# A change to a kernel

A Trainium2 kernel in raw Bass. Each change is traced through the code before it is run; then its result is given, and at the end why.

## The inputs

From the reference program:

~~~python
kernel_name = 'mk_macaron_d1_jaxref_r8_4f13b4'
~~~

The reference program's inputs, by name, type and shape:

~~~text
L0_attn_x: float32 [4, 1024, 128]
L0_attn_Wq: float32 [128, 128]
L0_attn_Wk: float32 [128, 128]
L0_attn_Wv: float32 [128, 128]
L0_attn_Wo: float32 [128, 128]
L0_attn_gamma: float32 [128]
L0_attn_beta: float32 [128]
L0_attn_Wg1: float32 [128, 8]
L0_attn_Wg2: float32 [8, 128]
L0_ffn_Wr: float32 [8, 128]
L0_ffn_br: float32 [8]
L0_ffn_W1: float32 [8, 512, 128]
L0_ffn_b1: float32 [8, 512]
L0_ffn_W2: float32 [8, 128, 512]
L0_ffn_b2: float32 [8, 128]
~~~

## The kernel

This version passes the check below. Parts that the changes do not touch are left out, as marked.

~~~python
from collections import namedtuple
from contextlib import ExitStack
import numpy as np
import concourse.bass as bass
from concourse import mybir
F32 = mybir.dt.float32
BF16 = mybir.dt.bfloat16
I32 = mybir.dt.int32
ALU = mybir.AluOpType
ACT = mybir.ActivationFunctionType
AX_X = mybir.AxisListType.X
P = 128
BATCH, SEQ, D = 4, 1024, 128
STEPS = SEQ // P
TOKEN_TILES = BATCH * STEPS
EXPERTS, FF = 8, 512
FB = FF // P
GROUPS = 2
GROUP_STEPS = STEPS // GROUPS
GROUP_TILES = TOKEN_TILES // GROUPS
SLOT_TILES = GROUP_TILES + EXPERTS - 1
LAYER_TILES = GROUPS * SLOT_TILES
# ... lines 23 to 25 left out
HEADS = 16
HD = D // HEADS
PAIRS = HEADS // 2
UH = HD * HD
UW = HEADS * UH
# ... lines 31 to 44 left out
SLOT_BUFS = 4
ROLL = 2 * SLOT_BUFS
BIAS_W = FF + D
def step(k, it=0):
    return Step(2 * it + k, it + k // 2, k % 2)
def slot(k, it=0):
    return Slot(ROLL * it + k, ROLL // SLOT_BUFS * it + k // SLOT_BUFS, k % SLOT_BUFS, k % 2)
def wait(eng, sem, value):
    if isinstance(value, int) and value <= 0:
        return
    eng.wait_ge(sem, value)
def rolled(eng, body, first, loop_from, loop_to, end, by=2, edge=lambda: None):
# ... lines 57 to 67 stand in the diff
    def __init__(self, eng, owner, most):
        self.eng, self.owner, self.most, self.regs = eng, owner, most, {}
    def forget(self):
# ... lines 71 to 77 left out
        self.eng, self.sem, self.k = eng, sem, 0
# ... lines 79 to 82 left out
def build(nc, x, w1t, bias, w2t, wrt, br, wqkv, wg1t, wg2, wo, gamma, beta, decay, const, out):
    with ExitStack() as ctx:
# ... lines 85 to 88 left out
        def sem(name):
            return ctx.enter_context(nc.semaphore(name))
# ... lines 91 to 93 left out
        res = sb("res", [P, TOKEN_TILES * D])
        normed = sb("normed", [P, TOKEN_TILES * D])
        w1_sb = sb("w1_sb", [P, EXPERTS * FF])
        w2_sb = sb("w2_sb", [P, EXPERTS * FF])
        biases = sb("biases", [P, EXPERTS * BIAS_W])
# ... lines 99 to 107 left out
        gb_sb = sb("gb_sb", [P, 2])
        upper_bf = sb("upper_bf", [P, P], BF16)
        ones_bf = sb("ones_bf", [P, P], BF16)
        xn = [sb(f"xn{i}", [P, BATCH * D]) for i in range(2)]
        xnT = [sb(f"xnT{i}", [P, BATCH * P]) for i in range(2)]
        rn = [sb(f"rn{i}", [P, BATCH * D]) for i in range(2)]
        rnT = [sb(f"rnT{i}", [P, BATCH * P]) for i in range(2)]
        qkv = [sb(f"qkv{i}", [P, BATCH * 3 * D]) for i in range(2)]
        gateT = [sb(f"gateT{i}", [P, BATCH * P]) for i in range(2)]
        outer_all = sb("outer_all", [P, 2 * BATCH * UW])
        outer = [outer_all[:, i * BATCH * UW:(i + 1) * BATCH * UW] for i in range(2)]
        zeros = outer_all[:, 0:SLOT_TILES * D]
        slot_y = outer_all[:, 0:LAYER_TILES * D]
# ... lines 121 to 124 left out
        o_all = sb("o_all", [P, BATCH * D])
        o_n = sb("o_n", [P, BATCH * D])
        o_nT = sb("o_nT", [P, BATCH * P])
        o_gT = sb("o_gT", [P, BATCH * P])
        carry = sb("carry", [P, BATCH * D])
# ... lines 130 to 137 stand in the diff
        total = sb("total", [P, GROUP_TILES * EXPERTS])
        upto = sb("upto", [P, GROUP_TILES * EXPERTS])
        place = sb("place", [P, GROUP_TILES * EXPERTS])
        pick = place
# ... lines 142 to 153 left out
        AHEAD, OUTPUT, ROUTED = 0, BATCH, 2 * BATCH
# ... lines 155 to 159 left out
        bank = [pb(f"bank{i}") for i in range(8)]
# ... lines 161 to 163 left out
        ident = cst("ident")
        per_batch = lambda ap, w=D: ap.rearrange("p (b d) -> p b d", b=BATCH)
        of_step = lambda t, s, w=BATCH * D: t[:, bass.ds(s.n * w, w)]
# ... lines 167 to 174 left out
        rn_done, rnT_ready, rnT_copied, rows_kept = sem("rn_done"), sem("rnT_ready"), sem("rnT_copied"), sem("rows_kept")
        logits_ready, logits_added = sem("logits_ready"), sem("logits_added")
        logits_added0 = [sem(f"logits_added0_{g}") for g in range(GROUPS)]
        ln_chain0 = [sem(f"ln_chain0_{g}") for g in range(GROUPS)]
        route_chain, onehot_ready, counts_ready, counts_read, slots_known, owners_known = (
            by_unit("route_chain"), by_unit("onehot_ready"), by_unit("counts_ready"), by_unit("counts_read"),
            by_unit("slots_known"), by_unit("owners_known"))
        rows_sorted, tokens_sorted, tokens_loaded = by_unit("rows_sorted"), by_unit("tokens_sorted"), by_unit("tokens_loaded")
        fetched = [sem(f"fetched{c}") for c in range(STEPS)]
        slot_loaded = [[sem(f"slot_loaded{l}_{b}") for b in range(SLOT_BUFS)] for l in range(LAYERS)]
        slotT_ready, slotT_copied, up_done, b1_added, hT_ready, hT_copied, down_done, b2_added = (
# ... lines 186 to 189 left out
        ln_chain, ln_ready, xn_done, xnT_ready, xnT_copied = (
            sem("ln_chain"), sem("ln_ready"), sem("xn_done"), sem("xnT_ready"), sem("xnT_copied"))
        qkv_ready, qkv_done, gate_ready, gate_done = sem("qkv_ready"), sem("qkv_done"), sem("gate_ready"), sem("gate_done")
        outer_done, kd_done, qT_ready, qdT_done = sem("outer_done"), sem("kd_done"), sem("qT_ready"), sem("qdT_done")
        state_ready, qS_done, o_in_done = sem("state_ready"), sem("qS_done"), sem("o_in_done")
        inter_ready, o_done, delta_ready, delta_masked, carry_done = (
            sem("inter_ready"), sem("o_done"), sem("delta_ready"), sem("delta_masked"), sem("carry_done"))
        on_done, onT_ready, onT_copied, gated, wo_ready, res_done = (
# ... lines 198 to 210 stand in the diff
            x_v = x.rearrange("(b c p) d -> p c b d", b=BATCH, p=P)
            out_v = out.rearrange("(b c p) d -> p c b d", b=BATCH, p=P)
            res_v = res[:, :].rearrange("p (c b d) -> p c b d", c=STEPS, b=BATCH)
            for c in range(STEPS):
                sp.dma_start(res_v[:, c], x_v[:, c]).then_inc(x_loaded[c], 16)
            sp.wait_ge(zeroed, 1)
# ... lines 217 to 220 left out
            for g in range(GROUPS):
                sp.dma_start(slot_tokens[g].rearrange("(p t) o -> p (t o)", p=P),
                             token_of[:, 0:SLOT_TILES]).then_inc(tokens_cleared, 16)
            AHEAD_LOADS = 5
            def experts(l):
                def load(s, g):
                    wait(sp, slotT_ready[l], s.n - SLOT_BUFS + 1)
                    sp.dma_start(slot_x[s.buf], slots_in[g][bass.ds((s.n - g * SLOT_TILES) * P, P), :]).then_inc(slot_loaded[l][s.buf], 16)
                def store(t, g):
# ... lines 230 to 259 stand in the diff
        @block.gpsimd
        def _(pool):
            pool.memset(zeros, 0.0).then_inc(zeroed, 1)
            pool.memset(token_of[:, :], NO_TOKEN).then_inc(no_token, 1)
            pool.memset(carry[:, :], 0.0).then_inc(carry_done, 1)
            def sort_rows(u):
                pool.wait_ge(rows_kept, u * GROUP_STEPS + GROUP_STEPS)
# ... lines 267 to 269 left out
                for t in range(GROUP_TILES):
                    at = (u % GROUPS * GROUP_TILES + t) * D
# ... lines 272 to 274 left out
            def sort_tokens(u):
                pool.wait_ge(token_ready, 1)
                pool.wait_ge(tokens_cleared, 16 * GROUPS)
                for t in range(GROUP_TILES):
                    at = u % GROUPS * GROUP_TILES + t
                    pool.indirect_dma_start(
                        slot_tokens[u % GROUPS], bass.IndirectOffsetOnAxis(ap=slot_of[u][:, t:t + 1], axis=0),
                        token[:, at:at + 1], None).then_inc(tokens_sorted[u], 16)
            def fetch(g, first, end):
                pool.wait_ge(y_stored[g], 16 * SLOT_TILES)
                for t in range(first, end):
                    at = (g * GROUP_TILES + t) * D
                    pool.indirect_dma_start(
# ... lines 288 to 297 stand in the diff
                        None, bounds_check=BATCH * SEQ - 1, oob_is_err=False,
                        compute_op=ALU.add).then_inc(y_scattered, 16)
            def decay_keys(n):
                pool.wait_ge(qkv_done, BATCH * (n + 1))
                wait(pool, delta_ready, n - 1)
# ... lines 303 to 305 left out
            def update_carry(n):
                pool.wait_ge(carry_done, n + 1)
                pool.tensor_tensor(carry_aged[:, :], carry[:, :], cst("decay_c").to_broadcast([P, BATCH * D]),
                                   ALU.mult).then_inc(carry_aged_done, 1)
                pool.wait_ge(carry_aged_done, n + 1)
                pool.wait_ge(delta_masked, n + 1)
                pool.tensor_tensor(carry[:, :], carry_aged[:, :], carry_new[:, :], ALU.add).then_inc(carry_done, 1)
            def outer_products(n):
                par = n % 2
# ... lines 315 to 330 stand in the diff
            share = GROUP_TILES // 4
            for n in range(STEPS):
                if n == 0:
                    pool.wait_ge(y_stored[1], 16 * SLOT_TILES)
# ... lines 335 to 338 left out
                    update_carry(n - 1)
                if n + 1 < STEPS:
# ... lines 341 to 350 stand in the diff
            act.dma_start(wr_sb[:, :], wrt).then_inc(router_loaded, 16)
            act.dma_start(br_sb[:, :], br.partition_broadcast(P)).then_inc(router_loaded, 16)
            act.wait_ge(x_loaded[GROUP_STEPS - 1], 16)
            act.dma_start(w1_sb[:, :], w1t).then_inc(expert_w_loaded, 16)
            act.dma_start(biases[:, :], bias.partition_broadcast(P)).then_inc(expert_w_loaded, 16)
# ... lines 356 to 361 left out
            def normalise(dst, src, par, col, done):
                for b in range(BATCH):
                    nc.scalar.activation(dst[:, b * D:(b + 1) * D], src(b), ACT.Identity,
                                         bias=shift[par][:, col + b:col + b + 1],
                                         scale=rstd[par][:, col + b:col + b + 1]).then_inc(done, 1)
            res_tile = lambda s: lambda b: res[:, bass.ds(s.n * BATCH * D + b * D, D)]
            def route_copy(r, par, src):
                act.wait_ge(rnT_ready, r + 1)
                wait(act, logits_ready, r - 1)
                nc.scalar.activation(rnT[par][:, :], src[:, :], ACT.Copy).then_inc(rnT_copied, 1)
            def expert_pass(l):
# ... lines 373 to 395 stand in the diff
                    act.wait_ge(qkv_ready, BATCH * s.n + b + 1)
                    nc.scalar.activation(qkv[s.par][:, b * 3 * D:(b + 1) * 3 * D], bank[3 + b % 2][:, 0:3 * D],
                                         ACT.Silu).then_inc(qkv_done, 1)
            def gate_tanh(s):
# ... lines 400 to 432 stand in the diff
                    at = slice((r * BATCH + b) * D, (r * BATCH + b + 1) * D)
                    last = nc.scalar.activation(normed[:, at], res[:, at], ACT.Identity, bias=shift[1][:, t:t + 1],
                                                scale=rstd[1][:, t:t + 1])
                last.then_inc(rows_kept, 1)
            for r in range(GROUP_STEPS):
                route_copy(r, r % 2, bank[r % 2])
            act.wait_ge(ln_chain0[1], SMALL + 2)
# ... lines 440 to 453 left out
        def _(dve):
            def tile_stats(col, src, tiles=BATCH):
                for b in range(tiles):
                    last = nc.vector.bn_stats(st[:, col + b, :], src(b))
                return last
# ... lines 459 to 505 left out
            def add_router_bias(at, src, tiles, added):
                n = tiles * EXPERTS
                nc.vector.tensor_tensor(
                    logits[:, bass.ds(at, n)].rearrange("p (b e) -> p b e", e=EXPERTS),
                    src[:, 0:n].rearrange("p (b e) -> p b e", e=EXPERTS),
                    br_sb[:, :].unsqueeze(1).to_broadcast([P, tiles, EXPERTS]), ALU.add).then_inc(added, 1)
# ... lines 512 to 516 left out
            def route_choose(u):
# ... lines 518 to 526 left out
                chain.link(nc.vector.tensor_tensor(pk, pk, cst("prefer").unsqueeze(1).to_broadcast(
                    [P, GROUP_TILES, EXPERTS]), ALU.mult))
                chain.link(nc.vector.tensor_reduce(best[:, :], pk, AX_X, ALU.max))
                chain.link(nc.vector.tensor_tensor(as_tile(onehot), pk, spread(best), ALU.is_equal))
# ... lines 531 to 538 stand in the diff
                chain.link(nc.vector.tensor_tensor_scan(upto[:, :], cst("not_first"), total[:, :], 0.0, ALU.mult, ALU.add))
                chain.link(nc.vector.tensor_scalar(tiles_e[:, :], by_expert(upto)[:, :, GROUP_TILES - 1], P / 2 - 0.5,
                                                   1.0 / P, ALU.add, ALU.mult))
                chain.link(nc.vector.tensor_scalar(tiles_e[:, :], tiles_e[:, :], ROUND, -ROUND, ALU.add, ALU.add))
                chain.link(nc.vector.tensor_tensor_scan(ends_e[:, :], cst("ones")[:, 0:EXPERTS], tiles_e[:, :], 0.0,
                                                        ALU.mult, ALU.add))
            def route_place(u):
                chain = chains[u]
                nc.vector.tensor_tensor(base_e[:, :], ends_e[:, :], tiles_e[:, :], ALU.subtract)
                chain.link(nc.vector.tensor_tensor(place[:, :], place[:, :], upto[:, :], ALU.add))
                chain.link(nc.vector.tensor_tensor(place[:, :], place[:, :], total[:, :], ALU.subtract))
                chain.link(nc.vector.scalar_tensor_tensor(out=by_expert(place), in0=base_e[:, :].unsqueeze(2).to_broadcast(
                    [P, EXPERTS, GROUP_TILES]), scalar=float(P), in1=by_expert(place), op0=ALU.mult, op1=ALU.add))
                chain.link(nc.vector.tensor_tensor(place[:, :], place[:, :], onehot[:, :], ALU.mult))
                chain.link(nc.vector.tensor_reduce(slot_of_f[:, :], as_tile(place), AX_X, ALU.add))
                nc.vector.tensor_copy(slot_of[u][:, :], slot_of_f[:, :]).then_inc(slots_known[u], 1)
            def route_owners(u):
# ... lines 556 to 564 left out
                nc.vector.tensor_scalar(owner[u // GROUPS][:, g * SLOT_TILES:(g + 1) * SLOT_TILES], owner_f[:, :], float(FF), None,
                                        ALU.mult).then_inc(owners_known[u], 1)
            def route(u):
                for part in (route_choose, route_read_counts, route_count, route_place, route_owners):
                    part(u)
            def expert_pass(l):
                experts = Experts(dve, owner_bias[l], (EXPERTS - 1) * BIAS_W)
# ... lines 572 to 599 stand in the diff
            def front(s):
                dve.wait_ge(qT_ready, s.n + 1)
                wait(dve, inter_ready, s.n - 1)
                nc.vector.tensor_tensor(per_batch(qdT[s.par][:, :]), per_batch(bank[5][:, :]),
                                        cst("decay_q").unsqueeze(1).to_broadcast([P, BATCH, P]),
                                        ALU.mult).then_inc(qdT_done, 1)
# ... lines 606 to 634 left out
            def gate(s):
                dve.wait_ge(onT_copied, s.n + 1)
                dve.wait_ge(gate_done, s.n + 1)
                wait(dve, wo_ready, s.n)
                nc.vector.scalar_tensor_tensor(out=o_gT[:, :], in0=gateT[s.par][:, :], scalar=1.0, in1=o_nT[:, :],
                                               op0=ALU.add, op1=ALU.mult).then_inc(gated, 1)
            def residual(s):
# ... lines 642 to 693 stand in the diff
            dve.wait_ge(router_loaded, 32)
            nc.vector.tensor_copy(token[:, :], cst("token")).then_inc(token_ready, 1)
# ... lines 696 to 698 left out
            for g in range(GROUPS):
                dve.wait_ge(logits_ready, (g + 1) * GROUP_STEPS)
                add_router_bias(g * GROUP_TILES * EXPERTS, bank[4 + g], GROUP_TILES, logits_added0[g])
                route(g)
            dve.wait_ge(expert_w_loaded, 48)
            b2_ = biases[:, :].rearrange("p (e w) -> p e w", e=EXPERTS)[:, :, FF:BIAS_W]
            nc.vector.tensor_scalar(b2_, b2_, 0.5, None, ALU.mult).then_inc(b2_halved, 1)
            dve.wait_ge(b2_halved, 1)
            dve.wait_ge(slots_cleared, 16 * GROUPS)
# ... lines 708 to 713 stand in the diff
        @block.tensor
        def _(pe):
            mm = nc.tensor.matmul
            def transpose4(dst, src, done):
                for b in range(BATCH):
                    last = nc.tensor.transpose(dst[:, b * P:(b + 1) * P], src(b), ident)
                last.then_inc(done, 1)
            def route_product(r, par, dst, at):
                pe.wait_ge(rnT_copied, r + 1)
                for b in range(BATCH):
                    last = mm(dst[:, at + b * EXPERTS:at + (b + 1) * EXPERTS], rnT[par][:, b * P:(b + 1) * P], wr_sb[:, :],
                              start=True, stop=True)
                last.then_inc(logits_ready, 1)
# ... lines 727 to 757 stand in the diff
                    if 0 <= k < LAYER_TILES:
# ... lines 759 to 782 stand in the diff
                pe.wait_ge(xnT_copied, s.n + 1)
                wait(pe, qkv_done, BATCH * s.n + b - 1)
                if b == 0:
                    wait(pe, onT_copied, s.n - 2)
                if b == 1:
                    wait(pe, logits_added, s.n - 4)
                mm(bank[3 + b % 2][:, 0:3 * D], xnT[s.par][:, b * P:(b + 1) * P], wqkv_sb[:, :],
                   start=True, stop=True).then_inc(qkv_ready, 1)
            def gate_product(s):
# ... lines 792 to 798 stand in the diff
                    u = outer[s.par][:, :].rearrange("p (b w) -> p b w", b=BATCH)[:, :, (2 * h + a) * UH:(2 * h + a + 1) * UH]
                    to = bank[h % 3][:, :].rearrange("p (b a w) -> p b a w", b=BATCH, a=2)[:, :, a, :]
                    last = mm(to, decay_sb[:, (2 * h + a) * P:(2 * h + a + 1) * P], u, start=True, stop=True)
                last.then_inc(state_ready, 1)
            def inter_product(s):
                pe.wait_ge(qdT_done, s.n + 1)
                pe.wait_ge(carry_done, s.n + 1)
                wait(pe, res_done, s.n - 1)
                for b in range(BATCH):
                    last = mm(bank[7][:, b * D:(b + 1) * D], qdT[s.par][:, b * P:(b + 1) * P], carry[:, b * D:(b + 1) * D],
# ... lines 809 to 820 left out
            def out_transpose(s):
                pe.wait_ge(on_done, BATCH * (s.n + 1))
                wait(pe, onT_copied, s.n)
                transpose4(bank[3], lambda b: o_n[:, b * D:(b + 1) * D], onT_ready)
            def out_product(s):
                pe.wait_ge(gated, s.n + 1)
                pe.wait_ge(o_done, min(s.n + 2, STEPS))
                for b in range(BATCH):
                    last = mm(bank[7][:, b * D:(b + 1) * D], o_gT[:, b * P:(b + 1) * P], wo_sb[:, :], start=True, stop=True)
                last.then_inc(wo_ready, 1)
            def route_transpose(s):
                pe.wait_ge(rn_done, BATCH * (s.n + 1))
                wait(pe, logits_added, s.n)
                transpose4(bank[4], lambda b: rn[s.par][:, b * D:(b + 1) * D], rnT_ready)
# ... lines 835 to 864 left out
            for g in range(GROUPS):
                for k in range(GROUP_STEPS + 1):
                    r = g * GROUP_STEPS + k
                    if k < GROUP_STEPS:
                        pe.wait_ge(rows_kept, r + 1)
                        wait(pe, rnT_copied, r - 1)
                        transpose4(bank[r % 2], lambda b: normed[:, (r * BATCH + b) * D:(r * BATCH + b + 1) * D], rnT_ready)
                    if k >= 1:
                        route_product(r - 1, (r - 1) % 2, bank[4 + g], (k - 1) * BATCH * EXPERTS)
                if g == 0:
                    pe.wait_ge(bf_ready, 1)
# ... lines 876 to 889 stand in the diff
                    route_counts(2)
                    pe.wait_ge(counts_read[2], 1)
            expert_pass(1)
def head_slopes():
    start = 2.0 ** (-2.0 ** (-(np.log2(HEADS) - 3)))
# ... lines 895 to 946 left out
~~~

## The check

Each version is built for the chip and then run in the instruction-level simulator with its race detector on. The run must end, and the outputs must be finite and agree with the reference within bounds. A version can fail by a data race, a semaphore race, a deadlock, NaN or inf, wrong values, a read of memory that it has not written, or a refusal by the build. The simulator fills memory that was never written with NaN and refuses most reads of bytes that still belong to an earlier tile.

## Change 1, to the kernel above

~~~diff
--- before.py
+++ after.py
@@ -57,11 +57,12 @@
     rounds = (loop_to - loop_from) // by
     for k in range(first, loop_from):
         body(k)
-    with eng.Fori(0, rounds) as it:
+    if rounds:
+        with eng.Fori(0, rounds) as it:
+            edge()
+            for k in range(loop_from, loop_from + by):
+                body(k, it)
         edge()
-        for k in range(loop_from, loop_from + by):
-            body(k, it)
-    edge()
     for k in range(loop_from + rounds * by, end):
         body(k)
 class Experts:
@@ -130,8 +131,8 @@
         carry_new = sb("carry_new", [P, BATCH * D])
         carry_aged = sb("carry_aged", [P, BATCH * D])
         h_pre, h_T = kd, qdT
-        slot_x = [o_all[:, i * D:(i + 1) * D] for i in range(SLOT_BUFS)]
-        slotT = [o_n[:, i * D:(i + 1) * D] for i in range(2)]
+        slot_x = [carry_aged[:, i * D:(i + 1) * D] for i in range(SLOT_BUFS)]
+        slotT = [carry_new[:, i * D:(i + 1) * D] for i in range(2)]
         logits = sb("logits", [P, TOKEN_TILES * EXPERTS])
         onehot = sb("onehot", [P, GROUP_TILES * EXPERTS])
         onehot_bf = sb("onehot_bf", [P, GROUP_TILES * EXPERTS], BF16)
@@ -198,13 +199,28 @@
             sem("on_done"), sem("onT_ready"), sem("onT_copied"), sem("gated"),
             sem("wo_ready"), sem("res_done"))
         b2_halved, carry_aged_done = sem("b2_halved"), sem("carry_aged_done")
-        counts = lambda u: bank[6] if u == 2 else bank[7]
-        COUNTS_AT = 2
-        TURNS = range(-2, STEPS + 3)
+        first_outer_done = sem("first_outer_done")
+        TURNS = range(-1, STEPS)
+        ln_turn = lambda k: max(k + 1, 0)
+        LAST_RES_AT = 4
+        EARLY_SCATTERS = 8
         ROUTE_TURN = GROUP_STEPS - 1 + 3
-        FIRST_ROLL, SECOND_ROLL = 2 * SLOT_BUFS, SLOT_TILES - 3
-        PASS_EDGES = (FIRST_ROLL, FIRST_ROLL + ROLL, SECOND_ROLL, SECOND_ROLL + ROLL, LAYER_TILES - (LAYER_TILES - 1 - SECOND_ROLL) % ROLL - 1)
+        slotT_bank, up_bank, hT_bank, down_bank = bank[0], bank[1], bank[2], bank[5]
+        counts_bank = bank[6]
+        SECOND_ROLL = SLOT_TILES - 3
+        FIRST_ROLL = [2 * SLOT_BUFS, SECOND_ROLL]
+        ROLL_END = SECOND_ROLL + (LAYER_TILES - 1 - SECOND_ROLL) // ROLL * ROLL
+        pass_edges = lambda l: ([FIRST_ROLL[l] + ROLL] if l == 0 else []) + [FIRST_ROLL[l], SECOND_ROLL, SECOND_ROLL + ROLL, ROLL_END]
         SMALL = 11
+        def outer_product(eng, n, half, b):
+            w = HEADS // 2
+            at = b * 3 * D + half * w * HD
+            k_ = qkv[n % 2][:, at + D:at + D + w * HD].unsqueeze(2).to_broadcast([P, w * HD, HD])
+            v_ = (qkv[n % 2][:, at + 2 * D:at + 2 * D + w * HD].rearrange("p (h e) -> p h e", e=HD)
+                  .unsqueeze(2).to_broadcast([P, w, HD, HD]))
+            u_ = outer[n % 2][:, b * UW + half * w * UH:b * UW + (half + 1) * w * UH]
+            return eng.tensor_tensor(u_.rearrange("p (h d e) -> p h d e", d=HD, e=HD),
+                                     k_.rearrange("p (h d) e -> p h d e", d=HD), v_, ALU.mult)
         block = ctx.enter_context(nc.Block())
         @block.sync
         def _(sp):
@@ -230,30 +246,36 @@
                     sp.wait_ge(b2_added[l], t + 1)
                     sp.dma_start(slots_out[g][bass.ds((t - g * SLOT_TILES) * P, P), :],
                                  slot_y[:, bass.ds(t * D, D)]).then_inc(y_stored[g], 16)
-                def move(k, it=0):
-                    if k + AHEAD_LOADS < LAYER_TILES:
-                        load(slot(k + AHEAD_LOADS, it), int(k + AHEAD_LOADS >= SLOT_TILES))
-                    if l == 0:
-                        if k >= 0:
-                            store(slot(k, it).n, int(k >= SLOT_TILES))
                 def load_tokens(g):
                     u = GROUPS * l + g
                     sp.wait_ge(tokens_sorted[u], 16 * GROUP_TILES)
                     sp.dma_start(token_of[:, g * SLOT_TILES:(g + 1) * SLOT_TILES],
                                  slot_tokens[g].rearrange("(t p) o -> p (t o)", p=P),
                                  allow_slow_non_contiguous=True).then_inc(tokens_loaded[u], 16)
+                def move(k, it=0):
+                    if l == 1 and k == LAST_RES_AT:
+                        store_res(STEPS - 2)
+                        store_res(STEPS - 1)
+                        load_tokens(0)
+                    if k + AHEAD_LOADS < LAYER_TILES:
+                        load(slot(k + AHEAD_LOADS, it), int(k + AHEAD_LOADS >= SLOT_TILES))
+                    if l == 0:
+                        if k >= 0:
+                            store(slot(k, it).n, int(k >= SLOT_TILES))
                 sp.wait_ge(rows_sorted[GROUPS * l], 16 * GROUP_TILES)
-                rolled(sp, move, -AHEAD_LOADS, SLOT_BUFS, SLOT_TILES - AHEAD_LOADS, SLOT_TILES - AHEAD_LOADS, by=ROLL)
+                rolled(sp, move, -AHEAD_LOADS, SLOT_BUFS if l == 0 else SLOT_TILES - AHEAD_LOADS, SLOT_TILES - AHEAD_LOADS,
+                       SLOT_TILES - AHEAD_LOADS, by=ROLL)
                 sp.wait_ge(rows_sorted[GROUPS * l + 1], 16 * GROUP_TILES)
+                rolled(sp, move, SLOT_TILES - AHEAD_LOADS, SLOT_TILES, LAYER_TILES - AHEAD_LOADS, LAYER_TILES, by=ROLL)
                 if l == 1:
-                    for g in range(GROUPS):
-                        load_tokens(g)
-                rolled(sp, move, SLOT_TILES - AHEAD_LOADS, SLOT_TILES, LAYER_TILES - AHEAD_LOADS, LAYER_TILES, by=ROLL)
+                    load_tokens(1)
             experts(0)
-            for c in range(STEPS):
+            def store_res(c):
                 sp.wait_ge(res_done, c + 1)
                 sp.dma_start(out_v[:, c], res_v[:, c]).then_inc(res_stored, 16)
-            sp.wait_ge(on_done, BATCH * STEPS)
+            for c in range(STEPS - 2):
+                store_res(c)
+            sp.wait_ge(carry_done, STEPS)
             experts(1)
             sp.wait_ge(res_stored, 16 * STEPS)
             sp.wait_ge(y_scattered, 16 * LAYER_TILES)
@@ -288,10 +310,10 @@
                         res[:, at:at + D], None, slots_out[g],
                         bass.IndirectOffsetOnAxis(ap=slot_of[g][:, t:t + 1], axis=0),
                         compute_op=ALU.add).then_inc(fetched[g * GROUP_STEPS + t // BATCH], 16)
-            def scatter(g):
+            def scatter(g, first, end):
                 pool.wait_ge(res_stored, 16 * STEPS)
                 pool.wait_ge(tokens_loaded[GROUPS + g], 16)
-                for t in range(g * SLOT_TILES, (g + 1) * SLOT_TILES):
+                for t in range(first, end):
                     pool.wait_ge(b2_added[1], t + 1)
                     pool.indirect_dma_start(
                         out, bass.IndirectOffsetOnAxis(ap=token_of[:, t:t + 1], axis=0), slot_y[:, t * D:(t + 1) * D],
@@ -315,16 +337,10 @@
                 pool.wait_ge(qkv_done, BATCH * (n + 1))
                 wait(pool, state_ready, PAIRS * (n - 1))
                 for h in range(2):
-                    for b in range(BATCH):
-                        w = HEADS // 2
-                        at = b * 3 * D + h * w * HD
-                        k_ = qkv[par][:, at + D:at + D + w * HD].unsqueeze(2).to_broadcast([P, w * HD, HD])
-                        v_ = (qkv[par][:, at + 2 * D:at + 2 * D + w * HD].rearrange("p (h e) -> p h e", e=HD)
-                              .unsqueeze(2).to_broadcast([P, w, HD, HD]))
-                        u_ = outer[par][:, b * UW + h * w * UH:b * UW + (h + 1) * w * UH]
-                        last = pool.tensor_tensor(u_.rearrange("p (h d e) -> p h d e", d=HD, e=HD),
-                                                  k_.rearrange("p (h d) e -> p h d e", d=HD), v_, ALU.mult)
-                    last.then_inc(outer_done, 1)
+                    if n > 0 or h > 0:
+                        for b in range(BATCH):
+                            last = outer_product(pool, n, h, b)
+                        last.then_inc(outer_done, 1)
             sort_rows(0)
             sort_rows(1)
             fetch(0, 0, GROUP_TILES)
@@ -341,10 +357,11 @@
                     decay_keys(n)
             sort_rows(2)
             sort_tokens(2)
+            scatter(0, 0, EARLY_SCATTERS)
             sort_rows(3)
             sort_tokens(3)
-            for g in range(GROUPS):
-                scatter(g)
+            scatter(0, EARLY_SCATTERS, SLOT_TILES)
+            scatter(1, SLOT_TILES, LAYER_TILES)
         @block.scalar
         def _(act):
             act.dma_start(const_sb[:, :], const).then_inc(const_loaded, 16)
@@ -373,23 +390,34 @@
                 def slotT_copy(t, par):
                     act.wait_ge(slotT_ready[l], t + 1)
                     wait(act, up_done[l], t - 1)
-                    nc.scalar.activation(slotT[par], bank[par][:, 0:P], ACT.Copy).then_inc(slotT_copied[l], 1)
+                    nc.scalar.activation(slotT[par], slotT_bank[:, 0:P], ACT.Copy).then_inc(slotT_copied[l], 1)
                 def relu_copy(t, par):
                     act.wait_ge(hT_ready[l], t + 1)
                     wait(act, down_done[l], t - 1)
-                    nc.scalar.activation(h_T[par][:, :], bank[4 + par][:, :], ACT.Relu).then_inc(hT_copied[l], 1)
+                    nc.scalar.activation(h_T[par][:, :], hT_bank[:, :], ACT.Relu).then_inc(hT_copied[l], 1)
+                between = ({LAYER_TILES: first_ahead} if l == 0 else {
+                    1: lambda: route_copy(STEPS + 5, 1, bank[4]), 2: lambda: normalise_output(8),
+                    3: lambda: output_copy(8), 4: lambda: normalise_routed(8), 5: lambda: keep_rows(8),
+                    6: lambda: route_copy(STEPS + 6, 0, bank[4]), 9: lambda: normalise_routed(9),
+                    10: lambda: keep_rows(9), 11: lambda: route_copy(STEPS + 7, 1, bank[4])})
                 def copies(k, it=0):
+                    if k in between:
+                        between[k]()
                     if k < LAYER_TILES:
                         slotT_copy(2 * it + k, k % 2)
                     if k >= 2:
                         relu_copy(2 * it + k - 2, k % 2)
-                rolled(act, copies, 0, 4, LAYER_TILES, LAYER_TILES + 2)
+                if l == 1:
+                    act.wait_ge(carry_done, STEPS)
+                rolled(act, copies, 0, 4 if l == 0 else 12, LAYER_TILES, LAYER_TILES + 2)
             def attn_front(s):
                 act.wait_ge(xnT_ready, s.n + 1)
                 wait(act, gate_ready, s.n - 1)
                 nc.scalar.activation(xnT[s.par][:, :], bank[5][:, :], ACT.Copy).then_inc(xnT_copied, 1)
                 wait(act, qS_done, PAIRS * (s.n - 1))
-                wait(act, outer_done, 2 * (s.n - 1))
+                wait(act, outer_done, 2 * (s.n - 1) - 1)
+                if s.n == 2:
+                    act.wait_ge(first_outer_done, 1)
                 wait(act, kd_done, s.n - 1)
                 wait(act, delta_ready, s.n - 1)
                 for b in range(BATCH):
@@ -400,33 +428,48 @@
                 act.wait_ge(gate_ready, s.n + 1)
                 wait(act, gated, s.n - 1)
                 nc.scalar.activation(gateT[s.par][:, :], bank[6][:, :], ACT.Tanh, scale=0.5).then_inc(gate_done, 1)
+            def normalise_output(k):
+                act.wait_ge(ln_ready, ln_turn(k) + 1)
+                wait(act, onT_ready, k - 1)
+                normalise(o_n, lambda b: o_all[:, b * D:(b + 1) * D], k % 2, OUTPUT, on_done)
+            def output_copy(k):
+                act.wait_ge(onT_ready, k)
+                wait(act, gated, k - 1)
+                nc.scalar.activation(o_nT[:, :], bank[3][:, :], ACT.Identity, bias=gb_sb[:, 1:2],
+                                     scale=gb_sb[:, 0:1]).then_inc(onT_copied, 1)
+            def normalise_routed(k):
+                s = step(k - 2)
+                act.wait_ge(ln_ready, ln_turn(k) + 1)
+                wait(act, rnT_ready, STEPS + s.n - 1)
+                normalise(rn[s.par], res_tile(s), k % 2, ROUTED, rn_done)
+            def keep_rows(k):
+                s = step(k - 2)
+                act.wait_ge(rn_done, BATCH * (s.n + 1))
+                nc.scalar.activation(of_step(normed, s), rn[s.par][:, :], ACT.Copy).then_inc(rows_kept, 1)
+            def normalise_ahead(n, par, col):
+                wait(act, xnT_ready, n - 1)
+                normalise(xn[n % 2], res_tile(step(n)), par, col, xn_done)
+            def first_ahead():
+                act.wait_ge(ln_ready, 1)
+                normalise_ahead(0, 0, 0)
+                normalise_ahead(1, 0, BATCH)
             def attention(k):
-                here = step(k)
-                if 0 <= k + 1 < STEPS:
+                if k + 1 < STEPS:
                     attn_front(step(k + 1))
                 if 0 <= k - 3:
                     route_copy(STEPS + k - 3, step(k - 3).par, bank[4])
-                if 0 <= k < STEPS:
-                    gate_tanh(here)
-                if k - 2 < STEPS:
-                    act.wait_ge(ln_ready, k + 3)
-                if 0 <= k - 1 < STEPS:
-                    wait(act, onT_ready, k - 1)
-                    normalise(o_n, lambda b: o_all[:, b * D:(b + 1) * D], here.par, OUTPUT, on_done)
-                if k + 2 < STEPS:
-                    wait(act, xnT_ready, k + 1)
-                    normalise(xn[here.par], res_tile(step(k + 2)), here.par, AHEAD, xn_done)
-                if 0 <= k - 1 < STEPS:
-                    act.wait_ge(onT_ready, k)
-                    wait(act, gated, k - 1)
-                    nc.scalar.activation(o_nT[:, :], bank[3][:, :], ACT.Identity, bias=gb_sb[:, 1:2],
-                                         scale=gb_sb[:, 0:1]).then_inc(onT_copied, 1)
-                if 0 <= k - 2 < STEPS:
-                    s = step(k - 2)
-                    wait(act, rnT_ready, STEPS + s.n - 1)
-                    normalise(rn[s.par], res_tile(s), here.par, ROUTED, rn_done)
-                    act.wait_ge(rn_done, BATCH * (s.n + 1))
-                    nc.scalar.activation(of_step(normed, s), rn[s.par][:, :], ACT.Copy).then_inc(rows_kept, 1)
+                if k >= 0:
+                    gate_tanh(step(k))
+                    act.wait_ge(ln_ready, ln_turn(k) + 1)
+                if 0 <= k - 1:
+                    normalise_output(k)
+                if 0 <= k and k + 2 < STEPS:
+                    normalise_ahead(k + 2, k % 2, AHEAD)
+                if 0 <= k - 1:
+                    output_copy(k)
+                if 0 <= k - 2:
+                    normalise_routed(k)
+                    keep_rows(k)
             def normalise_step(r):
                 for b in range(BATCH):
                     t = (r - GROUP_STEPS) * BATCH + b
@@ -531,8 +574,8 @@
                 nc.vector.tensor_copy(onehot_bf[:, :], onehot[:, :]).then_inc(onehot_ready[u], 1)
             def route_read_counts(u):
                 dve.wait_ge(counts_ready[u], 1)
-                nc.vector.tensor_copy(place[:, :], counts(u)[:, 0:n_counts])
-                nc.vector.tensor_copy(total[:, :], counts(u)[:, n_counts:2 * n_counts]).then_inc(counts_read[u], 1)
+                nc.vector.tensor_copy(place[:, :], counts_bank[:, 0:n_counts])
+                nc.vector.tensor_copy(total[:, :], counts_bank[:, n_counts:2 * n_counts]).then_inc(counts_read[u], 1)
             def route_count(u):
                 chain = chains[u]
                 dve.wait_ge(counts_read[u], 1)
@@ -572,28 +615,38 @@
                 def add_b1(t, par, e):
                     dve.wait_ge(up_done[l], t + 1)
                     wait(dve, hT_ready[l], t - 1)
-                    nc.vector.tensor_tensor(h_pre[par][:, :], bank[2 + par][:, :], biases[:, bass.ds(e, FF)],
+                    nc.vector.tensor_tensor(h_pre[par][:, :], up_bank[:, :], biases[:, bass.ds(e, FF)],
                                             ALU.add).then_inc(b1_added[l], 1)
                 def add_b2(t, par, e):
                     dve.wait_ge(down_done[l], t + 1)
-                    nc.vector.scalar_tensor_tensor(out=slot_y[:, bass.ds(t * D, D)], in0=bank[6 + par][:, 0:D], scalar=0.5,
+                    nc.vector.scalar_tensor_tensor(out=slot_y[:, bass.ds(t * D, D)], in0=down_bank[:, 0:D], scalar=0.5,
                                                    in1=biases[:, bass.ds(e + FF, D)], op0=ALU.mult,
                                                    op1=ALU.add).then_inc(b2_added[l], 1)
+                both = (OUTPUT, ROUTED + BATCH)
+                if l == 0:
+                    chain_at = lambda first, end: lambda: turn_small(-2, first, end, 0, 2 * BATCH)
+                    between = {ROLL_END: first_stats, ROLL_END + 1: chain_at(0, 5), ROLL_END + 2: chain_at(5, SMALL + 1)}
+                else:
+                    between = {
+                        0: lambda: (output_stats(8), residual_stats(8), turn_small(8, 0, SMALL + 1, *both)),
+                        3: lambda: router_bias(5), 4: lambda: gate(step(7)), 6: lambda: residual_stats(9),
+                        7: lambda: (turn_small(9, 0, 6, ROUTED, ROUTED + BATCH), router_bias(6)),
+                        8: lambda: turn_small(9, 6, SMALL + 1, ROUTED, ROUTED + BATCH),
+                        13: lambda: (router_bias(7), route_choose(3)), 14: lambda: route_read_counts(3),
+                        15: lambda: route_count(3), 16: lambda: route_place(3), 17: lambda: route_owners(3)}
                 def sums(k, it=0):
-                    if l == 1 and k in between:
-                        between[k](3)
+                    if k in between:
+                        between[k]()
                     if k < LAYER_TILES:
                         s = slot(k, it)
                         add_b1(s.n, s.par, experts.of(s, k))
-                        if k + 1 < LAYER_TILES and k + 1 not in PASS_EDGES:
+                        if k + 1 < LAYER_TILES and k + 1 not in pass_edges(l):
                             experts.of(slot(k + 1, it), k + 1)
                     if k >= 2:
                         s = slot(k - 2, it)
                         add_b2(s.n, s.par, experts.of(s, k - 2))
-                between = {1: route_choose, COUNTS_AT + 1: route_read_counts, COUNTS_AT + 2: route_count,
-                           COUNTS_AT + 3: route_place, COUNTS_AT + 4: route_owners}
                 dve.wait_ge(owners_known[GROUPS * l], 1)
-                rolled(dve, sums, 0, FIRST_ROLL, SLOT_TILES, SLOT_TILES - 3, by=ROLL, edge=experts.forget)
+                rolled(dve, sums, 0, FIRST_ROLL[l], SLOT_TILES, SLOT_TILES - 3, by=ROLL, edge=experts.forget)
                 dve.wait_ge(owners_known[GROUPS * l + 1], 1)
                 rolled(dve, sums, SLOT_TILES - 3, SLOT_TILES - 3, LAYER_TILES - 1, LAYER_TILES + 2, by=ROLL,
                        edge=experts.forget)
@@ -642,52 +695,64 @@
                 dve.wait_ge(wo_ready, s.n + 1)
                 nc.vector.scalar_tensor_tensor(out=of_step(res, s), in0=bank[7][:, :], scalar=0.5, in1=of_step(res, s),
                                                op0=ALU.mult, op1=ALU.add).then_inc(res_done, 1)
+            res_tile = lambda s: lambda b: res[:, (s * BATCH + b) * D:(s * BATCH + b + 1) * D]
+            def first_stats():
+                for c in range(2):
+                    dve.wait_ge(fetched[c], 16 * BATCH)
+                    last = tile_stats(c * BATCH, res_tile(c))
+                last.then_inc(ln_chain, 1)
+            def turn_small(k, first, end, lo, hi):
+                for i in range(first, end):
+                    small(i, lo, hi, k % 2, ln_chain, ln_turn(k) * (SMALL + 1), ln_ready)
+            def output_stats(k):
+                dve.wait_ge(o_done, k)
+                return tile_stats(OUTPUT, lambda b: o_all[:, b * D:(b + 1) * D])
+            def residual_stats(k):
+                residual(step(k - 2))
+                dve.wait_ge(res_done, k - 1)
+                tile_stats(ROUTED, res_tile(k - 2)).then_inc(ln_chain, 1)
+            def router_bias(s):
+                dve.wait_ge(logits_ready, STEPS + s + 1)
+                add_router_bias(s * BATCH * EXPERTS, bank[4], BATCH, logits_added)
+            def first_outer():
+                dve.wait_ge(qkv_done, BATCH)
+                for b in range(BATCH):
+                    last = outer_product(nc.vector, 0, 0, b)
+                last.then_inc(first_outer_done, 1)
             def attention(k):
                 here = step(k)
-                res_tile = lambda s: lambda b: res[:, (s * BATCH + b) * D:(s * BATCH + b + 1) * D]
-                cols, last = [], None
-                if k + 2 < STEPS:
-                    dve.wait_ge(fetched[k + 2], 16 * BATCH)
-                    last = tile_stats(AHEAD, res_tile(k + 2))
-                    cols.append(AHEAD)
-                if 0 <= k - 1 < STEPS:
-                    dve.wait_ge(o_done, k)
-                    last = tile_stats(OUTPUT, lambda b: o_all[:, b * D:(b + 1) * D])
-                    cols.append(OUTPUT)
-                if 0 <= k < STEPS:
+                if k >= 0:
+                    cols = []
+                    if k + 2 < STEPS:
+                        dve.wait_ge(fetched[k + 2], 16 * BATCH)
+                        last = tile_stats(AHEAD, res_tile(k + 2))
+                        cols.append(AHEAD)
+                    if 0 <= k - 1:
+                        last = output_stats(k)
+                        cols.append(OUTPUT)
                     times_q(here, 0)
-                if 0 <= k - 2 < STEPS:
-                    residual(step(k - 2))
-                    dve.wait_ge(res_done, k - 1)
-                    last = tile_stats(ROUTED, res_tile(k - 2))
-                    cols.append(ROUTED)
-                todo = ()
-                if cols:
-                    last.then_inc(ln_chain, 1)
-                    todo = iter(range(SMALL + 1))
+                    if 0 <= k - 2:
+                        residual_stats(k)
+                        cols.append(ROUTED)
+                    else:
+                        last.then_inc(ln_chain, 1)
                     lo, hi = min(cols), max(cols) + BATCH
-                def small_steps(count):
-                    for _, i in zip(range(count), todo):
-                        small(i, lo, hi, here.par, ln_chain, (k + 2) * (SMALL + 1), ln_ready)
-                if 0 <= k < STEPS:
                     for h in range(PAIRS):
-                        small_steps(1)
+                        turn_small(k, 2 * h, min(2 * h + 1, SMALL + 1), lo, hi)
                         if h + 1 < PAIRS:
                             times_q(here, h + 1)
-                        small_steps(1)
+                        turn_small(k, 2 * h + 1, min(2 * h + 2, SMALL + 1), lo, hi)
                         sum_d(here, h)
-                small_steps(SMALL + 1)
-                if 0 <= k + 1 < STEPS:
+                if k + 1 < STEPS:
                     front(step(k + 1))
-                if 0 <= k < STEPS:
+                if 0 <= k:
                     if k + 1 < STEPS:
                         mask_delta(here)
                     join(here)
-                if 0 <= k - 1 < STEPS:
+                if 0 <= k - 1:
                     gate(step(k - 1))
                 if 0 <= k - 3:
-                    dve.wait_ge(logits_ready, STEPS + k - 2)
-                    add_router_bias((k - 3) * BATCH * EXPERTS, bank[4], BATCH, logits_added)
+                    router_bias(k - 3)
             dve.wait_ge(const_loaded, 16)
             nc.vector.tensor_copy(upper_bf[:, :], cst("upper"))
             nc.vector.tensor_copy(ones_bf[:, :], cst("ones")).then_inc(bf_ready, 1)
@@ -708,6 +773,8 @@
             expert_pass(0)
             for k in TURNS:
                 attention(k)
+                if k == -1:
+                    first_outer()
                 if k == ROUTE_TURN:
                     route(2)
             expert_pass(1)
@@ -727,31 +794,31 @@
             def route_counts(u):
                 pe.wait_ge(onehot_ready[u], 1)
                 n = GROUP_TILES * EXPERTS
-                mm(counts(u)[:, 0:n], upper_bf[:, :], onehot_bf[:, :], start=True, stop=True)
-                mm(counts(u)[:, n:2 * n], ones_bf[:, :], onehot_bf[:, :], start=True, stop=True).then_inc(counts_ready[u], 1)
+                mm(counts_bank[:, 0:n], upper_bf[:, :], onehot_bf[:, :], start=True, stop=True)
+                mm(counts_bank[:, n:2 * n], ones_bf[:, :], onehot_bf[:, :], start=True, stop=True).then_inc(counts_ready[u], 1)
             def expert_pass(l):
                 experts = Experts(pe, owner[l], (EXPERTS - 1) * FF)
                 def slot_transpose(s):
                     pe.wait_ge(slot_loaded[l][s.buf], 16 * (s.round + 1))
-                    wait(pe, slotT_copied[l], s.n - 1)
-                    nc.tensor.transpose(bank[s.par][:, 0:P], slot_x[s.buf], ident).then_inc(slotT_ready[l], 1)
+                    wait(pe, slotT_copied[l], s.n)
+                    nc.tensor.transpose(slotT_bank[:, 0:P], slot_x[s.buf], ident).then_inc(slotT_ready[l], 1)
                 def up(s, e):
                     pe.wait_ge(slotT_copied[l], s.n + 1)
-                    wait(pe, b1_added[l], s.n - 1)
-                    mm(bank[2 + s.par][:, :], slotT[s.par], w1_sb[:, bass.ds(e, FF)],
+                    wait(pe, b1_added[l], s.n)
+                    mm(up_bank[:, :], slotT[s.par], w1_sb[:, bass.ds(e, FF)],
                        start=True, stop=True).then_inc(up_done[l], 1)
                 def h_transpose(s):
                     pe.wait_ge(b1_added[l], s.n + 1)
-                    wait(pe, hT_copied[l], s.n - 1)
+                    wait(pe, hT_copied[l], s.n)
                     for f in range(FB):
-                        last = nc.tensor.transpose(bank[4 + s.par][:, f * P:(f + 1) * P],
+                        last = nc.tensor.transpose(hT_bank[:, f * P:(f + 1) * P],
                                                    h_pre[s.par][:, f * P:(f + 1) * P], ident)
                     last.then_inc(hT_ready[l], 1)
                 def down(s, e):
                     pe.wait_ge(hT_copied[l], s.n + 1)
-                    wait(pe, b2_added[l], s.n - 1)
+                    wait(pe, b2_added[l], s.n)
                     for f in range(FB):
-                        last = mm(bank[6 + s.par][:, 0:D], h_T[s.par][:, f * P:(f + 1) * P],
+                        last = mm(down_bank[:, 0:D], h_T[s.par][:, f * P:(f + 1) * P],
                                   w2_sb[:, bass.ds(e + f * D, D)], start=(f == 0), stop=(f == FB - 1))
                     last.then_inc(down_done[l], 1)
                 def stages(k, it=0):
@@ -759,24 +826,32 @@
                         up(slot(k, it), experts.of(slot(k, it), k))
                     if 0 <= k - 2:
                         e_down = experts.of(slot(k - 2, it), k - 2)
-                    if k + 1 < LAYER_TILES and k + 1 not in PASS_EDGES:
+                    if k + 1 < LAYER_TILES and k + 1 not in pass_edges(l):
                         experts.of(slot(k + 1, it), k + 1)
                     if 0 <= k - 1 < LAYER_TILES:
                         h_transpose(slot(k - 1, it))
                     if k + 1 < LAYER_TILES:
                         slot_transpose(slot(k + 1, it))
-                    if l == 1 and k == COUNTS_AT + 1:
-                        pe.wait_ge(counts_read[3], 1)
                     if 0 <= k - 2:
                         down(slot(k - 2, it), e_down)
-                    if l == 1 and k == COUNTS_AT:
-                        route_counts(3)
+                    if l == 1 and k in between:
+                        between[k]()
+                route = lambda s: route_product(STEPS + s, s % 2, bank[4], 0)
+                between = {
+                    -1: lambda: (out_product(step(6)), route_transpose(step(5))), 1: lambda: route(5),
+                    2: lambda: out_transpose(step(7)), 5: lambda: (out_product(step(7)), route_transpose(step(6))),
+                    6: lambda: route(6), 10: lambda: route_transpose(step(7)), 11: lambda: route(7),
+                    13: lambda: route_counts(3)}
+                if l == 1:
+                    pe.wait_ge(qS_done, STEPS * PAIRS)
                 pe.wait_ge(owners_known[GROUPS * l], 1)
-                rolled(pe, stages, -1, FIRST_ROLL, SLOT_TILES, SLOT_TILES - 3, by=ROLL, edge=experts.forget)
+                rolled(pe, stages, -1, FIRST_ROLL[l], SLOT_TILES, SLOT_TILES - 3, by=ROLL, edge=experts.forget)
                 pe.wait_ge(owners_known[GROUPS * l + 1], 1)
                 rolled(pe, stages, SLOT_TILES - 3, SLOT_TILES - 3, LAYER_TILES - 1, LAYER_TILES + 2, by=ROLL, edge=experts.forget)
             def norm_transpose(s):
                 pe.wait_ge(xn_done, BATCH * (s.n + 1))
+                if s.n == 0:
+                    pe.wait_ge(b2_added[0], LAYER_TILES)
                 wait(pe, qdT_done, s.n)
                 transpose4(bank[5], lambda b: xn[s.par][:, b * D:(b + 1) * D], xnT_ready)
             def project(s, b):
@@ -792,7 +867,10 @@
                 wait(pe, delta_masked, s.n)
                 mm(bank[6][:, :], wg_sb[:, :], xnT[s.par][:, :], start=True, stop=True).then_inc(gate_ready, 1)
             def state_product(s, h):
-                pe.wait_ge(outer_done, 2 * s.n + 1 + h // (PAIRS // 2))
+                if s.n == 0 and h == 0:
+                    pe.wait_ge(first_outer_done, 1)
+                if s.n > 0 or h >= PAIRS // 2:
+                    pe.wait_ge(outer_done, 2 * s.n + h // (PAIRS // 2))
                 before = PAIRS * s.n + h - 3 if h >= 3 else PAIRS * (s.n - 1) + 6 + h if h < 2 else PAIRS * (s.n - 1) + 5
                 wait(pe, qS_done, before + 1)
                 for a in range(2):
@@ -876,14 +954,13 @@
                     route_counts(0)
             pe.wait_ge(counts_read[0], 1)
             route_counts(1)
-            pe.wait_ge(counts_read[1], 1)
             pe.wait_ge(attn_w_loaded, 16 * 6)
             mm(bank[7][:, 0:D], wg1_sb[:, :], wg2_sb[:, :], start=True, stop=True).then_inc(wg_ready, 1)
             pe.wait_ge(expert_w_loaded, 48)
             pe.wait_ge(wg_copied, 1)
             expert_pass(0)
             pe.wait_ge(decay_loaded, 16)
-            for k in TURNS[1:]:
+            for k in TURNS:
                 attention(k)
                 if k == ROUTE_TURN:
                     pe.wait_ge(delta_masked, k + 1)
~~~

### Trace

1. The hunks, in order.
   - `rolled`: no Fori and no `edge()` when `rounds` is 0.
   - `slot_x` moves from `o_all` to `carry_aged`; `slotT` moves from `o_n` to `carry_new`.
   - Constants: `TURNS` is -1..7. The expert pass uses single banks 0, 1, 2 and 5, and the counts use bank 6. New edge lists and a shared `outer_product` appear.
   - SP: the last two residual stores and `load_tokens(0)` go into pass 1 at k=4; `load_tokens(1)` comes last.
   - Pool: `scatter` is split, and half 0 of outer product 0 is dropped.
   - ACT and DVE: the turns 8 to 10 are spread over pass 1; turn -2 moves to the end of pass 0; DVE gets `first_outer`.
   - PE: depth-one waits, a `between` table, `b2_added[0]` before the first norm transpose, changed `outer_done` counts, and one removed `counts_read[1]` wait.

2. Rolled ranges. SLOT_TILES=16+7=23, LAYER_TILES=46, SECOND_ROLL=20, ROLL_END=20+25//8*8=44. For DVE in pass 0, rounds=(23-8)//8=1, so k=8..15 loop and 16..19 follow. In pass 1 rounds=(23-20)//8=0, so 0..19 are unrolled and nothing is repeated. The second part loops 20..27 three times and then runs 44..47. The edges {16,8,20,28,44} and {20,28,44} match the loop starts and ends. SP in pass 1 runs -5..17, then 18..22, the loop, and 39..45. Every `between` key lies in unrolled code: ACT at most 11 with the loop at 12, DVE at most 17, PE at most 13, and in pass 0 keys 44..46. The indices agree.

3. Could `slot_x` meet a carry update? `carry_done` is 1 from the memset plus updates 0..6, which makes 8. SP and ACT both wait `carry_done, STEPS` before pass 1, so the last reads of `carry_aged` and `carry_new` are over. After pass 0, update 0 comes behind `qkv_done`, which follows PE's pass-0 transposes and `up` products. That closes both directions.

4. PSUM. `slot_transpose` waits `slotT_copied[l], s.n`, `up` waits `b1_added[l], s.n`, `h_transpose` waits `hT_copied[l], s.n`, and `down` waits `b2_added[l], s.n`. Each is the previous reader of its single bank. Banks 0 to 2 entering pass 1 are covered by `pe.wait_ge(qS_done, STEPS * PAIRS)`. Bank 5 entering attention is covered by `pe.wait_ge(b2_added[0], LAYER_TILES)`. Router logits of group 1 in bank 5 are read by DVE before its first `b1_added[0]`, which `down(0)` follows through `hT_copied`. Counts 0 and 1 in bank 6 are separated by `counts_read[0]`; the removed wait guarded bank 7, which counts no longer use. No conflict shows.

5. LN counters. `ln_turn(-2)=0` and turn 0 gives 1, so the bases are 0, 12, 24. `first_stats` adds 1 and the small steps make the rest. ACT waits `ln_ready` 1, then k+2. Turns -2 and 0 both use par 0; does turn 0 overwrite columns still being read? Turn 0 writes columns 0..3, read by the normalise of step 0, whose `xn_done` leads to `qkv_done`, and DVE waits `qkv_done, BATCH` first. Step 1 reads columns 4..7. Clean.

6. Can the spread turns deadlock? At the end of pass 0, ACT k=46 waits `ln_ready` 1, given by DVE at k=46 before `add_b2(44)`. DVE k=45 needs `up(45)` and `relu_copy(43)`, both supplied by ACT k=45. Pass 1 goes as follows.
   - DVE k=0 feeds ACT k=2 (`on_done` 32).
   - PE k=2 transposes and ACT k=3 copies.
   - DVE k=4 gates and PE k=5 gives `wo_ready` 8.
   - DVE k=6 gives `res_done` 8.
   - Routing: PE -1, ACT 1, PE 1, DVE 3; then ACT 4, PE 5, ACT 6, PE 6, DVE 7; then DVE 8, ACT 9, PE 10, ACT 11, PE 11, DVE 13, PE 13, DVE 14.

   SP stops at k=4 with slots up to 8 loaded, while DVE k=6 needs only slots up to 7 in flight. Pool's early scatters need `b2_added[1]` 8, given at DVE k=9. `sort_rows(3)` then needs `rows_kept` 16 (ACT k=10) and the slots of DVE k=16, all reachable with slots up to 22. The order is acyclic.

7. `outer_done` is 1 after n=0 and 2n+1 after n. `state_product` waits 2n for half 0 and 2n+1 for half 1. `attn_front(s)` needs step s-2, so 2(s-2)+1 = 2(s-1)-1, and s=2 also waits `first_outer_done`. Correct.

8. What lived in the bytes that `first_outer` writes? `outer[0]` is `outer_all[0:4096]`, which is also `slot_y`. With half 0, b covers b*1024..b*1024+511, so b=3 writes 3072..3583. `slot_y` tile t covers t*128, so these are tiles 24..27, of group 1 (tiles 23..45). They are read by SP's `store`, whose completion is counted on `y_stored[1]`.

9. Is DVE ordered after those store DMAs? Pool waits `y_stored[1], 16 * SLOT_TILES` at n==0 before its own outer products. DVE's new writer waits only `qkv_done, BATCH`. Backwards: `qkv_done` needs `xnT_ready`, which needs `xn_done` and `b2_added[0]` 46. `xn_done` needs `ln_ready` 1, which needs `fetched[0]` and `fetched[1]`. Those come from `fetch(0, ...)`, which waits `y_stored[0]` only. `b2_added` orders the start of the stores after the DVE writes, not the end of the stores before the new writes. So b=0 and b=1, and b=2 (2048..2559, tiles 16..19), are covered by `y_stored[0]`; b=3 is not.

10. Might a later SP load stand in for completion? PE waits `slot_loaded` for slot 45, issued at k=40, after the store of tile 27. The Trainium skill (DMA: Bandwidth & Descriptors) says completion is not FIFO per issuing engine and only the full 16, not an intermediate value, means that all data landed. So issue order on SP gives no order here. Some PE attention lines and DVE lines 459 to 505 are left out; no printed line supplies a `y_stored[1]` wait to DVE.

11. Remaining places. DVE `tensor_tensor` on SBUF with equal start partitions is legal. In pass 1, `slot_y` is written only after PE's `down`, behind all state products. Scatter waits `res_stored` 128 and its own tokens. These hold.

12. The one fault found is DVE's b=3 write over `slot_y` tiles 24..27 against SP's store reads, with no ordering edge on any schedule. In time the stores are likely long finished, so values would probably stay right, but a race detector that tracks ordering should report it. The remaining doubt is an unseen wait, or a detector that grants order along a queue. The forecast is a data race.

Verdict before the run: it fails with a data race (chance of passing: 30 in 100).

### Result

The version passed the check.

## Why change 1 passed

A near version failed with a data race:

~~~text
PsumBankConflict: PSUM bank conflict (core 0): DVE READ(bank5) and the earlier PE WRITE(bank5) both use PSUM bank 5, partitions 0-31, and nothing orders them: the earlier instruction is PE instruction #533 and engine DVE is only synchronized with PE instructions through #529.
Prior Instruction I-6640 :  PE Matmult out=[dt.float32@bank5_set+384:[[512, 128], [1, 128]]] in=[dt.float32@const_sb_set:[[960, 128], [1, 128]], dt.float32@xn0_set+384:[[512, 128], [1, 128]]] start_tensor_calc=True stop_tensor_calc=True is_transpose=True tile_size=(128, 128) tile_position=(0, 0)  update:S[xnT_ready]++1
[cut]
~~~

From that version to this one:

~~~diff
--- before.py
+++ after.py
@@ -255,4 +255,5 @@
                 def move(k, it=0):
                     if l == 1 and k == LAST_RES_AT:
+                        store_res(STEPS - 2)
                         store_res(STEPS - 1)
                         load_tokens(0)
@@ -273,5 +274,5 @@
                 sp.wait_ge(res_done, c + 1)
                 sp.dma_start(out_v[:, c], res_v[:, c]).then_inc(res_stored, 16)
-            for c in range(STEPS - 1):
+            for c in range(STEPS - 2):
                 store_res(c)
             sp.wait_ge(carry_done, STEPS)
@@ -842,4 +843,6 @@
                     6: lambda: route(6), 10: lambda: route_transpose(step(7)), 11: lambda: route(7),
                     13: lambda: route_counts(3)}
+                if l == 1:
+                    pe.wait_ge(qS_done, STEPS * PAIRS)
                 pe.wait_ge(owners_known[GROUPS * l], 1)
                 rolled(pe, stages, -1, FIRST_ROLL[l], SLOT_TILES, SLOT_TILES - 3, by=ROLL, edge=experts.forget)
@@ -848,4 +851,6 @@
             def norm_transpose(s):
                 pe.wait_ge(xn_done, BATCH * (s.n + 1))
+                if s.n == 0:
+                    pe.wait_ge(b2_added[0], LAYER_TILES)
                 wait(pe, qdT_done, s.n)
                 transpose4(bank[5], lambda b: xn[s.par][:, b * D:(b + 1) * D], xnT_ready)
~~~

The easiest place to break was bank 5. Pass 0 now uses it as `down_bank`, and attention's first transposes write it as well. DVE posts `ln_ready` at k=46, before `add_b2` of tiles 44 and 45. ACT can therefore normalise step 0 and PE can reach `norm_transpose` while DVE has still to read bank 5. `pe.wait_ge(b2_added[0], LAYER_TILES)` makes PE wait for all 46 reads.

The near version lacks that wait. Its message shows a bank 5 write from `xn0`, updating `xnT_ready`, as PE #533, with DVE synchronized only through #529. The gap of four matches the four transposes. The DVE read is likely the last `add_b2`. The deciding bank rule comes from the message and the Trainium skill's PSUM page.

The feared `first_outer` write over tiles 24 to 27 is ordered too. The load of slot 45 is issued at k=40, after those stores, on the same SP queue, and PE waits for its full count before the work that ends in `b2_added[0]` 46. The skill's DMA page says that, on one engine's queue, a later descriptor's completion guarantees that earlier ones have finished reading. Both transfers span 128 partitions, so each uses all 16 engines. That the detector credits this same path is likely; the run does not show it.

On a chip. No chip run of this version is shown, and a pass in the simulator leaves that open.

The trace in hindsight. Step 10 went wrong: "completion is not FIFO per issuing engine ... So issue order on SP gives no order here." It had the right path, the later `slot_loaded` wait, but applied a rule about writes landing to a store that only reads SBUF. The hazard is a write after a read, and for a read the same DMA page does give an order: an earlier descriptor has finished reading when a later one on that engine's queue completes. The printed `load` and `store` both cover P rows and 128 partitions, so k is 16 for both and no engine is left out; `move` issues load 45 after store 27. That could be worked out before the run.

Steps 9 and 12 inherit the error: "with no ordering edge on any schedule" is false. Step 4 did name the bank 5 line that the near version lacks, but without noting that `ln_ready` comes before the last two `add_b2` reads, which is why the wait is needed.

To carry over. When a compute engine newly overwrites SBUF that a store DMA reads, check whether a fully awaited later DMA on the same queue covers the same 16 engines, since that proves the read finished. When a PSUM bank passes to a new phase, check that its first writer waits for the old phase's last reader.
